# A change to a kernel

A Trainium2 kernel in Tile for eight cores. Each change is traced through the code before it is run; then its result is given, and at the end why.

## The inputs

From the reference program:

~~~python
kernel_name = 'mk_xattn_ffn_d2_seqx_r4_952b55'
~~~

The reference program's inputs, by name, type and shape, before any split over the cores:

~~~text
x: bfloat16 [8, 256, 256]
ctx_1024: bfloat16 [8, 256, 256]
L0_ffn_w_gate: bfloat16 [768, 256]
L0_ffn_w_up: bfloat16 [768, 256]
L0_ffn_w_down: bfloat16 [256, 768]
L1_xattn_Wq: bfloat16 [256, 256]
L1_xattn_bq: bfloat16 [256]
L1_xattn_Wk: bfloat16 [256, 256]
L1_xattn_bk: bfloat16 [256]
L1_xattn_Wv: bfloat16 [256, 256]
L1_xattn_bv: bfloat16 [256]
L1_xattn_Wo: bfloat16 [256, 256]
L1_xattn_bo: bfloat16 [256]
L1_ffn_W1: bfloat16 [8, 256, 512]
L1_ffn_b1: bfloat16 [8, 512]
L1_ffn_W2: bfloat16 [8, 512, 256]
L1_ffn_b2: bfloat16 [8, 256]
L1_ffn_Wr: bfloat16 [256, 8]
L1_ffn_br: bfloat16 [8]
~~~

## The kernel

This version passes the check below. Parts that the changes do not touch are left out, as marked.

~~~python
from concourse import mybir
import numpy as np
import ml_dtypes
BF = mybir.dt.bfloat16
F = mybir.dt.float32
I16 = mybir.dt.int16
I32 = mybir.dt.int32
U16 = mybir.dt.uint16
ALU = mybir.AluOpType
AX = mybir.AxisListType
ACT = mybir.ActivationFunctionType
CORES = ("core_a", "core_b", "hbm")
QMAX = 32767.0
NEG = -1.0e30
BOUND2 = 57600.0
def input_shard_spec():
    return {
        "x": (CORES, None, None),
        "ctx_1024": (CORES, None, None),
        "L0_ffn_w_gate": (CORES, None),
        "L0_ffn_w_up": (CORES, None),
        "L0_ffn_w_down": (CORES, None),
    }
def _mask():
    m = np.full((32, 32), NEG, np.float32)
    for s in range(2):
        for q in range(16):
            for k in range(q + 1):
                m[s * 16 + q, s * 16 + k] = 0.0
    return np.tile(m, (4, 8)).astype(ml_dtypes.bfloat16)
def _consts(nc):
    ident = nc.inline_tensor(np.eye(128, dtype=np.float32).astype(ml_dtypes.bfloat16), name="c_ident")
    identf = nc.inline_tensor(np.eye(128, dtype=np.float32), name="c_identf")
    mask = nc.inline_tensor(_mask(), name="c_mask")
    sel = np.zeros((2, 2, 128), np.float32)
    sel[0, 0] = 1
    sel[1, 1] = 1
    sel = nc.inline_tensor(sel, name="c_sel")
    blk = nc.inline_tensor(np.repeat(np.eye(4, dtype=np.float32), 32, axis=0).astype(ml_dtypes.bfloat16), name="c_blk")
    desc = nc.inline_tensor(np.tile(np.arange(8, 0, -1, dtype=np.float32), (128, 2)), name="c_desc")
    return ident, identf, mask, sel, desc, blk
def kernel(tc, ins, outs):
    nc = tc.nc
    out = outs[0]
    mm = nc.tensor.matmul
    V = nc.vector
    A = nc.scalar
    P = nc.gpsimd
    x, ctx = ins["x"], ins["ctx_1024"]
    c_ident, c_identf, c_mask, c_sel, c_desc, c_blk = _consts(nc)
    E = mybir.EngineType
# ... lines 52 to 57 left out
    ):
        def sb(shape, dt, name):
            return sp.tile(shape, dt, name=name)
        def ps2(dt=F):
            return pp2.tile([128, 2, 512 if dt is F else 1024], dt, name="w2b", tag="w2b")
        def ps1(dt=F):
            return pp1.tile([128, 512 if dt is F else 1024], dt, name="w1b", tag="w1b")
        xt = sb([128, 2, 256], BF, "xt")
        ct = sb([128, 2, 272], BF, "ct")
        ident = sb([128, 128], BF, "ident")
# ... lines 68 to 70 left out
        identf = sb([128, 128], F, "identf")
        sel = sb([2, 2, 128], F, "sel")
        desc = sb([128, 2, 8], F, "desc")
        blk = sb([128, 4], BF, "blk")
# ... lines 75 to 80 left out
        b1 = sb([32, 128], BF, "b1")
        b2 = sb([8, 256], BF, "b2")
        w1 = sb([128, 8, 2, 512], BF, "w1")
        w2 = sb([128, 8, 4, 256], BF, "w2")
        ones = sb([128, 512], BF, "ones")
        mhalf = sb([128, 2, 1], F, "mhalf")
        xn0 = sb([128, 2, 272], BF, "xn0")
# ... lines 88 to 98 left out
        V.memset(gst[:], 0.0)
        def load(eng, dst, src):
            eng.dma_start(out=dst, in_=src)
        S = nc.sync
# ... lines 103 to 105 left out
        load(A, wraw[:, 0], ins["L0_ffn_w_up"][:, :])
        load(S, wraw[:, 1], ins["L0_ffn_w_gate"][:, :])
        load(S, wraw[0:96, 2], ins["L0_ffn_w_down"].rearrange("o (q c) -> q o c", q=3))
        load(S, mask[:], c_mask[:])
        for i in range(4):
            base = (i % 2) * 128 + (i // 2) * 64
            load(S, vA[:, :, i, 0:16], ctx[0, base : base + 64, :].rearrange("(g s) (h d) -> (s h) g d", s=8, d=16))
        for n, nm in enumerate(("Wq", "Wk", "Wv", "Wo")):
            load(S, wx[:, n], ins["L1_xattn_" + nm].rearrange("(t p) c -> p t c", p=128))
        load(S, identf[:], c_identf[:])
        load(S, sel[:], c_sel[:])
        load(S, blk[:], c_blk[:])
        for n, nm in enumerate(("bq", "bk")):
            load(S, bst[:, n], ins["L1_xattn_" + nm].rearrange("(o c) -> o c", o=1))
        for n, nm in enumerate(("bv", "bo")):
            load(S, bvo[:, n], ins["L1_xattn_" + nm].rearrange("(o c) -> o c", o=1))
        load(S, desc[:].rearrange("p a b -> p (a b)"), c_desc[:])
        load(S, wr[:], ins["L1_ffn_Wr"].rearrange("(k p) e -> p k e", p=128))
        load(S, br[:], ins["L1_ffn_br"].rearrange("(o c) -> o c", o=1))
        load(S, b1[:], ins["L1_ffn_b1"].rearrange("e (k f) -> (e k) f", f=128))
        load(S, b2[:], ins["L1_ffn_b2"][:, :])
        for h in range(2):
            load(S, w1[:, 4 * h : 4 * h + 4].rearrange("p e k f -> p (e k) f"), ins["L1_ffn_W1"][4 * h : 4 * h + 4].rearrange("e (k p) f -> p (e k) f", p=128))
            load(S, w2[:, 4 * h : 4 * h + 4].rearrange("p e k f -> p (e k) f"), ins["L1_ffn_W2"][4 * h : 4 * h + 4].rearrange("e (k p) f -> p (e k) f", p=128))
        gu_all = sb([128, 4, 8, 96], BF, "gu_all")
        dn_all = sb([128, 6, 8, 32], BF, "dn_all")
        evs = [sb([2, 8, 1], F, f"ev{r}") for r in range(4)]
# ... lines 133 to 137 left out
        ) as cc:
            def bcast(dst, src, sem, pat):
                cc.remote_dma_broadcast_einops(dst, src, remote_sem=cc.sems[sem], repeat=pat)
                cc.wait_inc(cc.sems[sem], 16, acquire=[dst])
            def warm(n):
                w = ps1()
                for _ in range(n):
                    mm(w[:, 0:256], lhsT=ident[:], rhs=ones[:, 0:256], start=True, stop=True)
            def stats(src, tag):
                st = sb([128, 2, 6], F, "st" + tag)
                mv = sb([128, 2, 2], F, "mv" + tag)
                rs = sb([128, 2, 1], F, "rs" + tag)
                for t in range(2):
                    V.bn_stats(st[:, t], src[:, t])
                for t in range(2):
                    V.bn_aggr(mv[:, t], st[:, t])
                V.tensor_scalar(rs[:], mv[:, :, 1:2], 1e-5, None, ALU.add)
                P.tensor_tensor(rs[:], rs[:], mhalf[:], ALU.pow)
                return mv, rs
            def head_transpose(src, dst, engs):
                w = ps2()
                wv = w[:].rearrange("p b (h s) -> p (b h) s", s=64)
                for h in range(16):
                    for i in range(4):
                        mm(
                            wv[32 * i : 32 * i + 32, h],
                            lhsT=src[:, i % 2, 16 * h : 16 * h + 32],
                            rhs=ident[:, 64 * (i // 2) : 64 * (i // 2) + 64],
                            start=True, stop=True, tile_position=(0, 32 * i),
                        )
                for b, eng in enumerate(engs):
                    o = dst[:, :, 8 * b : 8 * b + 8].rearrange("p s h -> p h s")
                    if eng is V:
                        V.tensor_copy(o, wv[:, 8 * b : 8 * b + 8])
                    else:
                        A.copy(o, wv[:, 8 * b : 8 * b + 8])
            def transpose_tok(src, w):
                for k in range(2):
                    for t in range(2):
                        nc.tensor.transpose(w[:, 256 * k + 128 * t : 256 * k + 128 * t + 128], src[:, t, 128 * k : 128 * k + 128], ident[:])
            kT = sb([128, 64, 16], BF, "kT")
            qT = sb([128, 64, 16], BF, "qT")
            cT = sb([128, 2, 256], BF, "cT")
            head_transpose(ct, kT, (A, A))
            w = ps1(BF)
            transpose_tok(ct, w)
            A.copy(cT[:].rearrange("p k s -> p (k s)"), w[:, 0:512])
            mv0, rs0 = stats(xt[:], "0")
            wv3 = wraw[:].rearrange("p m (b k) -> p (m b) k", k=32)
            am = sb([96, 24], F, "am")
            V.tensor_reduce(am[:], wv3, AX.X, ALU.max, apply_absolute_value=True)
            for t in range(2):
                V.tensor_scalar(xn0[:, t, 0:256], xt[:, t], mv0[:, t, 0:1], rs0[:, t], ALU.subtract, ALU.mult)
            ws = sb([96, 24], F, "ws")
            V.tensor_scalar(ws[:], am[:], 1.0 / 7.0, 1e-12, ALU.mult, ALU.max)
            wri = sb([96, 24], F, "wri")
            V.reciprocal(wri[:], ws[:])
            wq = sb([96, 24, 32], F, "wq")
            P.tensor_tensor(wq[:], wv3, wri[:].unsqueeze(2).to_broadcast([96, 24, 32]), ALU.mult)
            P.memset(wqT[:], 0.0)
            head_transpose(xn0, qT, (V, A))
            PT = sb([128, 4, 8, 32], BF, "PT")
            nmx = sb([128, 4, 8], BF, "nmx")
            pe = sb([128, 4, 8, 32], BF, "pe")
            sps = [ps1() for _ in range(4)]
            wi = sb([96, 24, 32], I16, "wi")
            wc = sb([96, 24, 32], F, "wc")
            wd = sb([96, 24, 32], BF, "wd")
            def scores(i):
                s = sps[i]
                for j in range(4):
                    mm(
                        s[32 * j : 32 * j + 32, 0:256],
                        lhsT=ident[32 * i : 32 * i + 32, 32 * i : 32 * i + 32],
                        rhs=mask[32 * i : 32 * i + 32, :],
                        start=True, stop=False, tile_position=(32 * i, 32 * j), skip_group_check=True,
                    )
                for g in range(8):
                    for j in range(4):
                        cols = slice(g * 8 + 2 * j, g * 8 + 2 * j + 2)
                        mm(
                            s[32 * j : 32 * j + 32, 32 * g : 32 * g + 32],
                            lhsT=qT[32 * i : 32 * i + 16, cols, :].rearrange("p s h -> p (s h)"),
                            rhs=kT[32 * i : 32 * i + 16, cols, :].rearrange("p s h -> p (s h)"),
                            start=False, stop=False, tile_position=(32 * i, 32 * j), skip_group_check=True,
                        )
                V.tensor_reduce(nmx[:, i], s[:, 0:256].rearrange("p (g k) -> p g k", k=32), AX.X, ALU.max, negate=True)
            def soft(i):
                s = sps[i]
                mm(
                    s[:, 0:256].rearrange("p (g k) -> p g k", k=32), lhsT=ident[:],
                    rhs=nmx[:, i].unsqueeze(2).to_broadcast([128, 8, 32]), start=False, stop=True, skip_group_check=True,
                )
                A.activation(pe[:, i].rearrange("p g k -> p (g k)"), s[:, 0:256], ACT.Exp, scale=0.25)
            def ptrans(i):
                V.transpose(PT[:, i].rearrange("p g k -> p (g k)"), pe[:, i].rearrange("p g k -> p (g k)"))
            def av(i):
                for g in range(8):
                    for j in range(4):
                        mm(
                            ops[j // 2][32 * i : 32 * i + 32, j % 2, 32 * g : 32 * g + 32],
                            lhsT=vA[32 * j : 32 * j + 32, g, i, :],
                            rhs=PT[32 * j : 32 * j + 32, i, g, :],
                            start=True, stop=True, tile_position=(32 * j, 32 * i),
                        )
# ... lines 243 to 263 left out
            wT = sb([128, 3, 2, 96], BF, "wT")
            wTp = ps1(BF)
            for m in range(3):
                for k in range(2):
                    nc.tensor.transpose(wTp[:, (2 * m + k) * 96 : (2 * m + k) * 96 + 96], wdv[:, m, k], ident[0:96, 0:96])
            oT = sb([128, 16, 8, 4, 2], BF, "oT")
            for j in range(4):
                src = ops[j // 2][:, j % 2, 0:256].rearrange("p (g s q) -> p g s q", g=8, s=2)
                dst = oT[:, :, :, j, :].rearrange("p q g s -> p g s q")
                if j % 2:
                    A.copy(dst, src)
                else:
                    V.tensor_copy(dst, src)
            A.copy(wT[:].rearrange("p m k i -> p (m k i)"), wTp[:, 0:576])
            bcast(gu_all[:], wT[:, 0:2].rearrange("p m k i -> p (m k) i"), 0, "R p k i -> S p k R i")
            bcast(dn_all[:], wT[:, 2].rearrange("p k (q o) -> p (k q) o", q=3), 1, "R p k i -> S p k R i")
# ... lines 280 to 299 left out
            b1T = sb([128, 32], F, "b1T")
            KT = sb([128, 4, 256], BF, "KT")
            bcol = sb([128, 2, 4], F, "bcol")
            bvT = sb([128, 2], BF, "bvT")
            bob = sb([128, 256], F, "bob")
            k2m = sb([4, 1], F, "k2m")
            def prep_w(n):
                w = ps1(BF)
                transpose_tok(wx[:, n], w)
                if n < 2:
                    A.copy(wqT[:, n, :, :, 0:16], w[:, 0:512].rearrange("p (k h d) -> p k h d", k=2, d=16))
                else:
                    A.copy(wvoT[:, n - 2], w[:, 0:512].rearrange("p (k c) -> p k c", k=2))
            def prep_bias():
                w = ps1()
                for n in range(2):
                    for hg in range(4):
                        mm(w[:, 4 * n + hg : 4 * n + hg + 1], lhsT=bqk[:, n, 4 * hg : 4 * hg + 4].rearrange("p h d -> p (h d)"), rhs=ones[0:1, 0:1], start=True, stop=True)
                for k in range(2):
                    mm(w[:, 8 + k : 9 + k], lhsT=bvo[0:1, 0, 128 * k : 128 * k + 128], rhs=ones[0:1, 0:1], start=True, stop=True)
                A.copy(bcol[:].rearrange("p n g -> p (n g)"), w[:, 0:8])
                A.copy(bvT[:], w[:, 8:10])
            def proj(dst_ps, n, src, hg):
                o = dst_ps[:, 256 * (hg % 2) : 256 * (hg % 2) + 256]
                for k in range(2):
                    mm(o, lhsT=wqT[:, n, k, 4 * hg : 4 * hg + 4].rearrange("p h d -> p (h d)"), rhs=src[:, k], start=(k == 0), stop=(k == 1))
                return o
            def prep_kv():
                for hp in range(2):
                    w = ps1()
                    o = [proj(w, 1, cT, hg) for hg in (2 * hp, 2 * hp + 1)]
                    for b in range(2):
                        hg = 2 * hp + b
                        A.activation(KT[:, hg], o[b], ACT.Identity, bias=bcol[:, 1, hg : hg + 1])
                w = ps1()
                for t in range(2):
                    for k in range(2):
                        mm(w[:, 256 * t : 256 * t + 256], lhsT=cT[:, k, 128 * t : 128 * t + 128], rhs=wvoT[:, 0, k], start=(k == 0), stop=(k == 1))
                A.copy(V1[:, :, :, 0:16], w[:].rearrange("p (t h d) -> p t h d", t=2, d=16))
            def prep_o():
                prep_w(3)
                w = ps1(BF)
                nc.tensor.transpose(w[:, 0:32], b1[:], ident[0:32, 0:32])
                A.copy(b1T[:], w[:, 0:32])
                w = ps1()
                mm(w[:, 0:256], lhsT=ones[0:1, 0:128], rhs=bvo[:, 1], start=True, stop=False)
                for k in range(2):
                    mm(w[:, 0:256], lhsT=bvT[:, k : k + 1].to_broadcast([128, 128]), rhs=wvoT[:, 1, k], start=False, stop=(k == 1))
                A.copy(bob[:], w[:, 0:256])
            def norm2(src, dst, tag):
                sq = sb([128, 4, 256], BF, "sq" + tag)
                V.tensor_tensor(sq[:], src[:], src[:], ALU.mult)
                w = ps2()
                for b in range(2):
                    mm(w[0:4, b], lhsT=blk[:], rhs=sq[:, 2 * b : 2 * b + 2].rearrange("p g s -> p (g s)"), start=True, stop=True)
                V.tensor_reduce(dst[:], w[0:4].rearrange("p b f -> p (b f)"), AX.X, ALU.max)
            prep_bias()
            prep_w(1)
            prep_w(2)
            prep_w(0)
            prep_kv()
            def send_max(loc, n, r):
                tp = ps2()
                nc.tensor.transpose(tp[0:n, 0, 0:128], loc[:], identf[:])
                V.tensor_reduce(gst[0:n, r : r + 1], tp[0:n, 0, 0:128], AX.X, ALU.max)
                bcast(evs[r][:], gst[:, r : r + 1], 2 + r, "R p f -> S p R f")
            def recv_max(n, r, floor):
                gp = ps2()
                for f in range(n):
                    mm(gp[:, 0, 8 * f : 8 * f + 8], lhsT=sel[:, f], rhs=evs[r][:].rearrange("p r f -> p (r f)"), start=True, stop=True)
                u = sb([128, n], F, f"gu{r}")
                inv = sb([128, n], F, f"gi{r}")
                junk = sb([128, 8 * n], F, f"gj{r}")
                for f in reversed(range(n)):
                    V.tensor_scalar(junk[:, 8 * f : 8 * f + 8], gp[:, 0, 8 * f : 8 * f + 8], 1.0 / QMAX, floor, ALU.mult, ALU.max, accum_out=u[:, f : f + 1])
                V.reciprocal(inv[:], u[:])
                return u, inv
            def floor_over(s, tag):
                f = sb([128, 1], F, "fl" + tag)
                V.reciprocal(f[:], s)
                V.tensor_scalar(f[:], f[:], 1e-12, None, ALU.mult)
                return f[:]
# ... lines 382 to 385 left out
            am1 = sb([128, 2], F, "am1")
            V.tensor_reduce(am1[:], yc[:], AX.X, ALU.max, apply_absolute_value=True)
            lm = sb([128, 1], F, "lm0")
            lj = sb([128, 2], F, "lj0")
            V.tensor_tensor_reduce(lj[:], am1[:], rs1[:].rearrange("p t o -> p (t o)"), 1.0, 0.0, ALU.mult, ALU.max, accum_out=lm[:])
            send_max(lm, 1, 0)
            xn1 = sb([128, 2, 256], F, "xn1")
            for t in range(2):
                V.tensor_scalar(xn1[:, t], yc[:, t], rs1[:, t], None, ALU.mult)
            xp = ps1()
            for t in range(2):
                for k in range(2):
                    nc.tensor.transpose(xp[:, 256 * k + 128 * t : 256 * k + 128 * t + 128], xn1[:, t, 128 * k : 128 * k + 128], identf[:])
            norm2(KT, k2m, "k")
            prep_o()
            s1, i1 = recv_max(1, 0, 1e-12)
            xi = sb([128, 2, 256], I16, "xi")
            xq = sb([128, 2, 256], BF, "xq")
            V.tensor_scalar(xi[:, 0], xp[:, 0:256], i1[:], None, ALU.mult)
            A.activation(xi[:, 1], xp[:, 256:512], ACT.Copy, scale=i1[:])
            for k in range(2):
                V.tensor_copy(xq[:, k], xi[:, k])
            fl2 = floor_over(s1[:], "2")
            guv = gu_all[:].rearrange("p (m k) r i -> p m k (r i)", m=2)
            p01 = [[ps1(), ps1()] for _ in range(2)]
            p2 = ps2()
            def piece(m, p):
                return p01[p][m][:] if p < 2 else p2[:, m]
            lp = sb([128, 2, 3], F, "lp")
            for p in range(3):
                for m in range(2):
                    for c in (2 * p, 2 * p + 1):
                        for k in range(2):
                            mm(piece(m, p)[:, 256 * (c % 2) : 256 * (c % 2) + 256], lhsT=guv[:, m, k, 128 * c : 128 * c + 128], rhs=xq[:, k], start=(k == 0), stop=(k == 1))
                    if p < 2:
                        V.tensor_reduce(lp[:, m, p : p + 1], piece(m, p), AX.X, ALU.max, apply_absolute_value=True)
            for m in range(2):
                V.tensor_reduce(lp[:, m, 2:3], piece(m, 2), AX.X, ALU.max, apply_absolute_value=True)
            lg = sb([128, 2], F, "lg")
            V.tensor_reduce(lg[:], lp[:], AX.X, ALU.max)
            send_max(lg, 2, 1)
            u2, i2 = recv_max(2, 1, fl2)
            nu = sb([128, 3, 512], I16, "nu")
            ng = sb([128, 3, 512], I16, "ng")
            th = sb([128, 3, 512], F, "th")
# ... lines 431 to 456 left out
            for p in range(3):
                if p == 1:
                    A.activation(nf[:, p], ff[:, p], ACT.Copy, scale=i3[:])
                else:
                    V.tensor_scalar(nf[:, p], ff[:, p], i3[:], None, ALU.mult)
                V.tensor_tensor(ff[:, p], nf[:, p], nu[:, p], ALU.mult)
                V.tensor_reduce(l4[:, p : p + 1], ff[:, p], AX.X, ALU.max, apply_absolute_value=True)
            l4m = sb([128, 1], F, "l4m")
            V.tensor_reduce(l4m[:], l4[:], AX.X, ALU.max)
            warm(16)
            send_max(l4m, 1, 3)
            r4 = sb([128, 1], F, "r4")
            V.scalar_tensor_tensor(r4[:], u3[:], r3[:], s2[:, 0:1], ALU.mult, ALU.mult)
            fl4 = floor_over(r4[:], "4")
            warm(12)
            u4, i4 = recv_max(1, 3, fl4)
            no = sb([128, 3, 512], I16, "no")
            nob = sb([128, 6, 256], BF, "nob")
            V.tensor_scalar(no[:, 0], ff[:, 0], i4[:], None, ALU.mult)
            A.activation(no[:, 1], ff[:, 1], ACT.Copy, scale=i4[:])
            V.tensor_copy(nob[:, 0:2], no[:, 0].rearrange("p (c s) -> p c s", c=2))
            V.tensor_scalar(no[:, 2], ff[:, 2], i4[:], None, ALU.mult)
            V.tensor_copy(nob[:, 2:4], no[:, 1].rearrange("p (c s) -> p c s", c=2))
            V.tensor_copy(nob[:, 4:6], no[:, 2].rearrange("p (c s) -> p c s", c=2))
# ... lines 481 to 490 left out
            warm(16)
            xn2 = sb([128, 2, 256], BF, "xn2")
            mv2, rs2 = stats(x2[:], "2")
            x2b = sb([128, 2, 256], F, "x2b")
            for t in range(2):
                V.tensor_tensor(x2b[:, t], x2[:, t], bob[:], ALU.add)
            for t in range(2):
                V.tensor_scalar(xn2[:, t], x2[:, t], mv2[:, t, 0:1], rs2[:, t], ALU.subtract, ALU.mult)
            xT2 = sb([128, 2, 256], BF, "xT2")
            w = ps1(BF)
            transpose_tok(xn2, w)
            A.copy(xT2[:, 0], w[:, 0:256])
            V.tensor_copy(xT2[:, 1], w[:, 256:512])
            Qa = sb([128, 4, 256], BF, "Qa")
            for hp in range(2):
                w = ps1()
                o = [proj(w, 0, xT2, hg) for hg in (2 * hp, 2 * hp + 1)]
                V.tensor_scalar(Qa[:, 2 * hp], o[0], bcol[:, 0, 2 * hp : 2 * hp + 1], None, ALU.add)
                A.activation(Qa[:, 2 * hp + 1], o[1], ACT.Identity, bias=bcol[:, 0, 2 * hp + 1 : 2 * hp + 2])
            On = sb([128, 2, 256], BF, "On")
            rcd = sb([128, 2, 16], F, "rcd")
            q2m = sb([4, 1], F, "q2m")
            flag = sb([1, 1], I32, "flag")
            nd = [ps1(), ps1()]
            ndv = [n_[:, 0:272].rearrange("p (t h d) -> p t h d", t=2, d=17) for n_ in nd]
            tiles = {}
            def st(n):
                hg, hp = n // 2, n % 2
                s = ps2()
                for kt in range(2):
                    for h4 in (2 * hp, 2 * hp + 1):
                        mm(
                            s[:, h4 % 2, 256 * kt : 256 * kt + 256],
                            lhsT=KT[32 * h4 : 32 * h4 + 32, hg, 128 * kt : 128 * kt + 128],
                            rhs=Qa[32 * h4 : 32 * h4 + 32, hg, :],
                            start=True, stop=True, tile_position=(32 * h4, 0),
                        )
                px = rp.tile([128, 2, 2, 256], BF, name="pexp")
                A.activation(px[:].rearrange("p b k q -> p b (k q)"), s[:], ACT.Exp, scale=0.25)
                tiles[n] = px
            def pv(n):
                px = tiles.pop(n)
                for b in range(2):
                    for qt in range(2):
                        for kt in range(2):
                            mm(
                                ndv[n // 4][:, qt, (2 * n + b) % 8], lhsT=px[:, b, kt, 128 * qt : 128 * qt + 128],
                                rhs=V1[:, kt, 2 * n + b], start=(kt == 0), stop=(kt == 1),
                            )
            def normalize(half):
                hs = slice(8 * half, 8 * half + 8)
                for t in range(2):
                    V.reciprocal(rcd[:, t, hs], ndv[half][:, t, :, 16])
                    V.tensor_tensor(
                        On[:, t, 128 * half : 128 * half + 128].rearrange("p (h d) -> p h d", d=16), ndv[half][:, t, :, 0:16],
                        rcd[:, t, hs].unsqueeze(2).to_broadcast([128, 8, 16]), ALU.mult,
                    )
            def run(lo, hi):
                st(lo)
                for n in range(lo, hi):
                    if n + 1 < hi:
                        st(n + 1)
                    pv(n)
            def true_max():
                ngm = sb([128, 4, 2, 4, 32], BF, "ngm")
                P.memset(ngm[:], 0.0)
                for hg in range(4):
                    for hp in range(2):
                        s = ps2()
                        for h4 in (2 * hp, 2 * hp + 1):
                            for qt in range(2):
                                mm(
                                    s[:, h4 % 2, 256 * qt : 256 * qt + 256],
                                    lhsT=Qa[32 * h4 : 32 * h4 + 16, hg, 128 * qt : 128 * qt + 128],
                                    rhs=KT[32 * h4 : 32 * h4 + 16, hg, :],
                                    start=True, stop=True, tile_position=(32 * h4, 0),
                                )
                        V.tensor_reduce(
                            ngm[:, hg, :, 2 * hp : 2 * hp + 2, 16].rearrange("p q h -> p h q"),
                            s[:].rearrange("p b (q k) -> p b q k", q=2), AX.X, ALU.max, negate=True,
                        )
                    mp = ps1()
                    for qt in range(2):
                        mm(mp[:, 128 * qt : 128 * qt + 128], lhsT=ngm[:, hg, qt].rearrange("p h d -> p (h d)"), rhs=ident[:], start=True, stop=True)
                    V.tensor_tensor(Qa[:, hg], mp[:, 0:256], Qa[:, hg], ALU.add)
            norm2(Qa, q2m, "q")
            run(0, 2)
            fp = ps1()
            mm(fp[0:1, 0:1], lhsT=q2m[:], rhs=k2m[:], start=True, stop=True)
            V.tensor_scalar(flag[:], fp[0:1, 0:1], BOUND2, None, ALU.is_gt)
            run(2, 6)
            fv = nc.values_load(flag[0:1, 0:1], engines=[E.PE, E.DVE, E.Activation, E.Pool])
            with tc.If(fv != 0):
                true_max()
                run(0, 6)
            normalize(0)
            run(6, 8)
            normalize(1)
            OT = sb([128, 2, 256], BF, "OT")
            op = ps2()
            for k in range(2):
                w = ps1(BF)
                for t in range(2):
                    nc.tensor.transpose(w[:, 128 * t : 128 * t + 128], On[:, t, 128 * k : 128 * k + 128], ident[:])
                A.copy(OT[:, k], w[:, 0:256])
            for k in range(2):
                for t in range(2):
                    mm(op[:, t, 0:256], lhsT=OT[:, k, 128 * t : 128 * t + 128], rhs=wvoT[:, 1, k], start=(k == 0), stop=(k == 1))
            x3 = sb([128, 2, 256], F, "x3")
            for t in range(2):
                V.tensor_tensor(x3[:, t], op[:, t, 0:256], x2b[:, t], ALU.add)
            warm(14)
            xn3 = sb([128, 2, 256], BF, "xn3")
            mv3, rs3 = stats(x3[:], "3")
            for t in range(2):
                V.tensor_scalar(xn3[:, t], x3[:, t], mv3[:, t, 0:1], rs3[:, t], ALU.subtract, ALU.mult)
            xT3 = sb([128, 2, 256], BF, "xT3")
            w = ps1(BF)
            transpose_tok(xn3, w)
            A.copy(xT3[:, 0], w[:, 0:256])
            V.tensor_copy(xT3[:, 1], w[:, 256:512])
            hTs = [sb([128, 4, 256], BF, f"hT{e}") for e in range(8)]
            oh = sb([128, 2, 8], F, "oh")
            acc = sb([128, 2, 256], F, "acc")
            mine = sb([128, 2, 256], BF, "mine")
            ohb = sb([128, 2, 8], BF, "ohb")
            ohT = sb([8, 256], BF, "ohT")
            def router():
                rlp = ps1()
                rl = rlp[:, 0:16].rearrange("p (t e) -> p t e", t=2)
                for t in range(2):
                    mm(rl[:, t], lhsT=ones[0:1, 0:128], rhs=br[:], start=True, stop=False)
                    for k in range(2):
                        mm(rl[:, t], lhsT=xT3[:, k, 128 * t : 128 * t + 128], rhs=wr[:, k], start=False, stop=(k == 1))
                return rl
            def pick(rl):
                lmx = sb([128, 2, 1], F, "lmx")
                V.tensor_reduce(lmx[:], rl, AX.X, ALU.max)
                key = sb([128, 2, 8], F, "key")
                V.tensor_tensor(key[:], rl, lmx[:].to_broadcast([128, 2, 8]), ALU.is_equal)
                V.tensor_tensor(key[:], key[:], desc[:], ALU.mult)
                V.tensor_reduce(lmx[:], key[:], AX.X, ALU.max)
                V.tensor_tensor(oh[:], key[:], lmx[:].to_broadcast([128, 2, 8]), ALU.is_equal)
                V.tensor_copy(ohb[:], oh[:])
            def bias2():
                w = ps1(BF)
                for t in range(2):
                    nc.tensor.transpose(w[0:8, 128 * t : 128 * t + 128], ohb[:, t], ident[:])
                V.tensor_copy(ohT[:], w[0:8, 0:256])
            def bias2b():
                yb = ps1()
                for t in range(2):
                    mm(yb[:, 256 * t : 256 * t + 256], lhsT=ohT[:, 128 * t : 128 * t + 128], rhs=b2[:], start=True, stop=True)
                for t in range(2):
                    V.tensor_tensor(acc[:, t], yb[:, 256 * t : 256 * t + 256], x3[:, t], ALU.add)
            def up(e, nv):
                hpz = ps2()
                hvs = [hpz[:, f // 2, 256 * (f % 2) : 256 * (f % 2) + 256] for f in range(4)]
                for f in range(4):
                    for k in range(2):
                        mm(hvs[f], lhsT=w1[:, e, k, 128 * f : 128 * f + 128], rhs=xT3[:, k], start=(k == 0), stop=(k == 1))
                for f in range(4):
                    hv = hvs[f]
                    bias = b1T[:, 4 * e + f : 4 * e + f + 1]
                    if f < 4 - nv:
                        A.activation(hTs[e][:, f], hv, ACT.Relu, bias=bias)
                    else:
                        V.tensor_scalar(hTs[e][:, f], hv, bias, 0.0, ALU.add, ALU.max)
            def down(e, t):
                y = ps1()
                for f in range(4):
                    mm(y[:, 0:256], lhsT=hTs[e][:, f, 128 * t : 128 * t + 128], rhs=w2[:, e, f], start=(f == 0), stop=(f == 3))
                V.scalar_tensor_tensor((mine if e == 7 else acc)[:, t], y[:, 0:256], oh[:, t, e : e + 1], acc[:, t], ALU.mult, ALU.add)
            def emit(t):
                bcast(every[t][:], mine[:, t], 6 + t, "R p f -> S p R f")
                nc.sync.dma_start(out=out[:, 128 * t : 128 * t + 128, :].rearrange("r p c -> p r c"), in_=every[t][:])
            rl = router()
            up(0, 1)
            pick(rl)
            up(1, 1)
            bias2()
            up(2, 1)
            bias2b()
            for e in range(3, 8):
                down(e - 3, 0)
                up(e, 1)
            for e in range(5, 8):
                down(e, 0)
            emit(0)
            for e in range(8):
                down(e, 1)
            emit(1)
~~~

## The check

Each version is built for the chip and then run in the instruction-level simulator with its race detector on. The run must end, and the outputs must be finite and agree with the reference within bounds. A version can fail by a data race, a semaphore race, a deadlock, NaN or inf, wrong values, a read of memory that it has not written, or a refusal by the build. The simulator fills memory that was never written with NaN and refuses most reads of bytes that still belong to an earlier tile. Tile gives a tile its slot at its first write; tiles of one tag take their slots in the order in which the code first writes them, while other ready work may be reordered; a deadlock over slots is found when the kernel is built.

## Change 1, to the kernel above

~~~diff
--- before.py
+++ after.py
@@ -112,21 +112,27 @@
             load(S, vA[:, :, i, 0:16], ctx[0, base : base + 64, :].rearrange("(g s) (h d) -> (s h) g d", s=8, d=16))
         for n, nm in enumerate(("Wq", "Wk", "Wv", "Wo")):
             load(S, wx[:, n], ins["L1_xattn_" + nm].rearrange("(t p) c -> p t c", p=128))
+        def load1(e):
+            load(S, w1[:, e : e + 2].rearrange("p e k f -> p (e k) f"), ins["L1_ffn_W1"][e : e + 2].rearrange("e (k p) f -> p (e k) f", p=128))
+        def load2(eng, e):
+            load(eng, w2[:, e : e + 2].rearrange("p e k f -> p (e k) f"), ins["L1_ffn_W2"][e : e + 2].rearrange("e (k p) f -> p (e k) f", p=128))
+        load1(0)
         load(S, identf[:], c_identf[:])
         load(S, sel[:], c_sel[:])
         load(S, blk[:], c_blk[:])
+        load1(2)
         for n, nm in enumerate(("bq", "bk")):
             load(S, bst[:, n], ins["L1_xattn_" + nm].rearrange("(o c) -> o c", o=1))
         for n, nm in enumerate(("bv", "bo")):
             load(S, bvo[:, n], ins["L1_xattn_" + nm].rearrange("(o c) -> o c", o=1))
+        load1(4)
         load(S, desc[:].rearrange("p a b -> p (a b)"), c_desc[:])
         load(S, wr[:], ins["L1_ffn_Wr"].rearrange("(k p) e -> p k e", p=128))
         load(S, br[:], ins["L1_ffn_br"].rearrange("(o c) -> o c", o=1))
+        load1(6)
         load(S, b1[:], ins["L1_ffn_b1"].rearrange("e (k f) -> (e k) f", f=128))
         load(S, b2[:], ins["L1_ffn_b2"][:, :])
-        for h in range(2):
-            load(S, w1[:, 4 * h : 4 * h + 4].rearrange("p e k f -> p (e k) f"), ins["L1_ffn_W1"][4 * h : 4 * h + 4].rearrange("e (k p) f -> p (e k) f", p=128))
-            load(S, w2[:, 4 * h : 4 * h + 4].rearrange("p e k f -> p (e k) f"), ins["L1_ffn_W2"][4 * h : 4 * h + 4].rearrange("e (k p) f -> p (e k) f", p=128))
+        load2(S, 0)
         gu_all = sb([128, 4, 8, 96], BF, "gu_all")
         dn_all = sb([128, 6, 8, 32], BF, "dn_all")
         evs = [sb([2, 8, 1], F, f"ev{r}") for r in range(4)]
@@ -154,7 +160,7 @@
                 V.tensor_scalar(rs[:], mv[:, :, 1:2], 1e-5, None, ALU.add)
                 P.tensor_tensor(rs[:], rs[:], mhalf[:], ALU.pow)
                 return mv, rs
-            def head_transpose(src, dst, engs):
+            def head_transpose_k(src, dst):
                 w = ps2()
                 wv = w[:].rearrange("p b (h s) -> p (b h) s", s=64)
                 for h in range(16):
@@ -165,29 +171,48 @@
                             rhs=ident[:, 64 * (i // 2) : 64 * (i // 2) + 64],
                             start=True, stop=True, tile_position=(0, 32 * i),
                         )
-                for b, eng in enumerate(engs):
-                    o = dst[:, :, 8 * b : 8 * b + 8].rearrange("p s h -> p h s")
-                    if eng is V:
-                        V.tensor_copy(o, wv[:, 8 * b : 8 * b + 8])
-                    else:
-                        A.copy(o, wv[:, 8 * b : 8 * b + 8])
+                for b in range(2):
+                    A.copy(dst[:, 8 * b : 8 * b + 8], wv[:, 8 * b : 8 * b + 8])
+            def head_transpose_q(src, dst):
+                for b in range(2):
+                    w = ps1()
+                    wv = w[:].rearrange("p (h s) -> p h s", s=32)
+                    for h in range(16):
+                        for i in range(4):
+                            base = 64 * (i // 2) + 32 * b
+                            mm(
+                                wv[32 * i : 32 * i + 32, h],
+                                lhsT=src[:, i % 2, 16 * h : 16 * h + 32],
+                                rhs=ident[:, base : base + 32],
+                                start=True, stop=True, tile_position=(0, 32 * i),
+                            )
+                    (A.copy if b else V.tensor_copy)(dst[:, 32 * b : 32 * b + 32].rearrange("p s h -> p h s"), wv)
             def transpose_tok(src, w):
                 for k in range(2):
                     for t in range(2):
                         nc.tensor.transpose(w[:, 256 * k + 128 * t : 256 * k + 128 * t + 128], src[:, t, 128 * k : 128 * k + 128], ident[:])
-            kT = sb([128, 64, 16], BF, "kT")
+            def transpose_two(src, dst):
+                for k in range(2):
+                    w = ps1(BF)
+                    for t in range(2):
+                        nc.tensor.transpose(w[:, 128 * t : 128 * t + 128], src[:, t, 128 * k : 128 * k + 128], ident[:])
+                    if k:
+                        V.tensor_copy(dst[:, k], w[:, 0:256])
+                    else:
+                        A.copy(dst[:, k], w[:, 0:256])
+            kT = sb([128, 16, 64], BF, "kT")
             qT = sb([128, 64, 16], BF, "qT")
             cT = sb([128, 2, 256], BF, "cT")
-            head_transpose(ct, kT, (A, A))
+            head_transpose_k(ct, kT)
             w = ps1(BF)
             transpose_tok(ct, w)
             A.copy(cT[:].rearrange("p k s -> p (k s)"), w[:, 0:512])
             mv0, rs0 = stats(xt[:], "0")
+            for t in range(2):
+                V.tensor_scalar(xn0[:, t, 0:256], xt[:, t], mv0[:, t, 0:1], rs0[:, t], ALU.subtract, ALU.mult)
             wv3 = wraw[:].rearrange("p m (b k) -> p (m b) k", k=32)
             am = sb([96, 24], F, "am")
             V.tensor_reduce(am[:], wv3, AX.X, ALU.max, apply_absolute_value=True)
-            for t in range(2):
-                V.tensor_scalar(xn0[:, t, 0:256], xt[:, t], mv0[:, t, 0:1], rs0[:, t], ALU.subtract, ALU.mult)
             ws = sb([96, 24], F, "ws")
             V.tensor_scalar(ws[:], am[:], 1.0 / 7.0, 1e-12, ALU.mult, ALU.max)
             wri = sb([96, 24], F, "wri")
@@ -195,7 +220,7 @@
             wq = sb([96, 24, 32], F, "wq")
             P.tensor_tensor(wq[:], wv3, wri[:].unsqueeze(2).to_broadcast([96, 24, 32]), ALU.mult)
             P.memset(wqT[:], 0.0)
-            head_transpose(xn0, qT, (V, A))
+            head_transpose_q(xn0, qT)
             PT = sb([128, 4, 8, 32], BF, "PT")
             nmx = sb([128, 4, 8], BF, "nmx")
             pe = sb([128, 4, 8, 32], BF, "pe")
@@ -218,7 +243,7 @@
                         mm(
                             s[32 * j : 32 * j + 32, 32 * g : 32 * g + 32],
                             lhsT=qT[32 * i : 32 * i + 16, cols, :].rearrange("p s h -> p (s h)"),
-                            rhs=kT[32 * i : 32 * i + 16, cols, :].rearrange("p s h -> p (s h)"),
+                            rhs=kT[32 * i : 32 * i + 16, :, cols].rearrange("p h s -> p s h"),
                             start=False, stop=False, tile_position=(32 * i, 32 * j), skip_group_check=True,
                         )
                 V.tensor_reduce(nmx[:, i], s[:, 0:256].rearrange("p (g k) -> p g k", k=32), AX.X, ALU.max, negate=True)
@@ -270,7 +295,7 @@
             for j in range(4):
                 src = ops[j // 2][:, j % 2, 0:256].rearrange("p (g s q) -> p g s q", g=8, s=2)
                 dst = oT[:, :, :, j, :].rearrange("p q g s -> p g s q")
-                if j % 2:
+                if j // 2:
                     A.copy(dst, src)
                 else:
                     V.tensor_copy(dst, src)
@@ -337,22 +362,23 @@
                         mm(w[:, 256 * t : 256 * t + 256], lhsT=cT[:, k, 128 * t : 128 * t + 128], rhs=wvoT[:, 0, k], start=(k == 0), stop=(k == 1))
                 A.copy(V1[:, :, :, 0:16], w[:].rearrange("p (t h d) -> p t h d", t=2, d=16))
             def prep_o():
-                prep_w(3)
-                w = ps1(BF)
-                nc.tensor.transpose(w[:, 0:32], b1[:], ident[0:32, 0:32])
-                A.copy(b1T[:], w[:, 0:32])
-                w = ps1()
+                w = ps2(BF)
+                nc.tensor.transpose(w[:, 0, 0:32], b1[:], ident[0:32, 0:32])
+                A.copy(b1T[:], w[:, 0, 0:32])
+                w = ps2()[:, 0]
                 mm(w[:, 0:256], lhsT=ones[0:1, 0:128], rhs=bvo[:, 1], start=True, stop=False)
                 for k in range(2):
                     mm(w[:, 0:256], lhsT=bvT[:, k : k + 1].to_broadcast([128, 128]), rhs=wvoT[:, 1, k], start=False, stop=(k == 1))
                 A.copy(bob[:], w[:, 0:256])
-            def norm2(src, dst, tag):
+            def norm2(src, dst, tag, pool=None):
                 sq = sb([128, 4, 256], BF, "sq" + tag)
                 V.tensor_tensor(sq[:], src[:], src[:], ALU.mult)
-                w = ps2()
+                part = sb([4, 2], F, "sp" + tag)
                 for b in range(2):
-                    mm(w[0:4, b], lhsT=blk[:], rhs=sq[:, 2 * b : 2 * b + 2].rearrange("p g s -> p (g s)"), start=True, stop=True)
-                V.tensor_reduce(dst[:], w[0:4].rearrange("p b f -> p (b f)"), AX.X, ALU.max)
+                    w = ps1() if pool else ps2()[:, 0]
+                    mm(w[0:4, 0:512], lhsT=blk[:], rhs=sq[:, 2 * b : 2 * b + 2].rearrange("p g s -> p (g s)"), start=True, stop=True)
+                    V.tensor_reduce(part[:, b : b + 1], w[0:4, 0:512], AX.X, ALU.max)
+                V.tensor_reduce(dst[:], part[:], AX.X, ALU.max)
             prep_bias()
             prep_w(1)
             prep_w(2)
@@ -392,17 +418,19 @@
             xn1 = sb([128, 2, 256], F, "xn1")
             for t in range(2):
                 V.tensor_scalar(xn1[:, t], yc[:, t], rs1[:, t], None, ALU.mult)
-            xp = ps1()
+            xp = [ps1(), ps1()]
             for t in range(2):
                 for k in range(2):
-                    nc.tensor.transpose(xp[:, 256 * k + 128 * t : 256 * k + 128 * t + 128], xn1[:, t, 128 * k : 128 * k + 128], identf[:])
-            norm2(KT, k2m, "k")
-            prep_o()
+                    nc.tensor.transpose(xp[k][:, 128 * t : 128 * t + 128], xn1[:, t, 128 * k : 128 * k + 128], identf[:])
+            prep_w(3)
+            warm(3)
             s1, i1 = recv_max(1, 0, 1e-12)
             xi = sb([128, 2, 256], I16, "xi")
             xq = sb([128, 2, 256], BF, "xq")
-            V.tensor_scalar(xi[:, 0], xp[:, 0:256], i1[:], None, ALU.mult)
-            A.activation(xi[:, 1], xp[:, 256:512], ACT.Copy, scale=i1[:])
+            V.tensor_scalar(xi[:, 0], xp[0][:, 0:256], i1[:], None, ALU.mult)
+            A.activation(xi[:, 1], xp[1][:, 0:256], ACT.Copy, scale=i1[:])
+            for e in (2, 4, 6):
+                load2(A, e)
             for k in range(2):
                 V.tensor_copy(xq[:, k], xi[:, k])
             fl2 = floor_over(s1[:], "2")
@@ -424,6 +452,8 @@
             lg = sb([128, 2], F, "lg")
             V.tensor_reduce(lg[:], lp[:], AX.X, ALU.max)
             send_max(lg, 2, 1)
+            prep_o()
+            norm2(KT, k2m, "k")
             u2, i2 = recv_max(2, 1, fl2)
             nu = sb([128, 3, 512], I16, "nu")
             ng = sb([128, 3, 512], I16, "ng")
@@ -463,12 +493,12 @@
                 V.tensor_reduce(l4[:, p : p + 1], ff[:, p], AX.X, ALU.max, apply_absolute_value=True)
             l4m = sb([128, 1], F, "l4m")
             V.tensor_reduce(l4m[:], l4[:], AX.X, ALU.max)
-            warm(16)
+            warm(24)
             send_max(l4m, 1, 3)
             r4 = sb([128, 1], F, "r4")
             V.scalar_tensor_tensor(r4[:], u3[:], r3[:], s2[:, 0:1], ALU.mult, ALU.mult)
             fl4 = floor_over(r4[:], "4")
-            warm(12)
+            warm(3)
             u4, i4 = recv_max(1, 3, fl4)
             no = sb([128, 3, 512], I16, "no")
             nob = sb([128, 6, 256], BF, "nob")
@@ -497,23 +527,21 @@
             for t in range(2):
                 V.tensor_scalar(xn2[:, t], x2[:, t], mv2[:, t, 0:1], rs2[:, t], ALU.subtract, ALU.mult)
             xT2 = sb([128, 2, 256], BF, "xT2")
-            w = ps1(BF)
-            transpose_tok(xn2, w)
-            A.copy(xT2[:, 0], w[:, 0:256])
-            V.tensor_copy(xT2[:, 1], w[:, 256:512])
+            transpose_two(xn2, xT2)
             Qa = sb([128, 4, 256], BF, "Qa")
-            for hp in range(2):
-                w = ps1()
-                o = [proj(w, 0, xT2, hg) for hg in (2 * hp, 2 * hp + 1)]
-                V.tensor_scalar(Qa[:, 2 * hp], o[0], bcol[:, 0, 2 * hp : 2 * hp + 1], None, ALU.add)
-                A.activation(Qa[:, 2 * hp + 1], o[1], ACT.Identity, bias=bcol[:, 0, 2 * hp + 1 : 2 * hp + 2])
+            for hg in range(4):
+                o = proj(ps1(), 0, xT2, hg)
+                if hg % 2:
+                    A.activation(Qa[:, hg], o, ACT.Identity, bias=bcol[:, 0, hg : hg + 1])
+                else:
+                    V.tensor_scalar(Qa[:, hg], o, bcol[:, 0, hg : hg + 1], None, ALU.add)
             On = sb([128, 2, 256], BF, "On")
             rcd = sb([128, 2, 16], F, "rcd")
             q2m = sb([4, 1], F, "q2m")
             flag = sb([1, 1], I32, "flag")
             nd = [ps1(), ps1()]
             ndv = [n_[:, 0:272].rearrange("p (t h d) -> p t h d", t=2, d=17) for n_ in nd]
-            tiles = {}
+            pxs = [sb([128, 2, 2, 256], BF, f"pexp{n}") for n in range(8)]
             def st(n):
                 hg, hp = n // 2, n % 2
                 s = ps2()
@@ -525,11 +553,10 @@
                             rhs=Qa[32 * h4 : 32 * h4 + 32, hg, :],
                             start=True, stop=True, tile_position=(32 * h4, 0),
                         )
-                px = rp.tile([128, 2, 2, 256], BF, name="pexp")
+                px = pxs[n]
                 A.activation(px[:].rearrange("p b k q -> p b (k q)"), s[:], ACT.Exp, scale=0.25)
-                tiles[n] = px
             def pv(n):
-                px = tiles.pop(n)
+                px = pxs[n]
                 for b in range(2):
                     for qt in range(2):
                         for kt in range(2):
@@ -551,8 +578,8 @@
                     if n + 1 < hi:
                         st(n + 1)
                     pv(n)
+            ngm = sb([128, 4, 2, 4, 32], BF, "ngm")
             def true_max():
-                ngm = sb([128, 4, 2, 4, 32], BF, "ngm")
                 P.memset(ngm[:], 0.0)
                 for hg in range(4):
                     for hp in range(2):
@@ -573,18 +600,35 @@
                     for qt in range(2):
                         mm(mp[:, 128 * qt : 128 * qt + 128], lhsT=ngm[:, hg, qt].rearrange("p h d -> p (h d)"), rhs=ident[:], start=True, stop=True)
                     V.tensor_tensor(Qa[:, hg], mp[:, 0:256], Qa[:, hg], ALU.add)
-            norm2(Qa, q2m, "q")
-            run(0, 2)
+            st(0)
+            st(1)
+            norm2(Qa, q2m, "q", ps1)
+            pv(0)
+            st(2)
             fp = ps1()
             mm(fp[0:1, 0:1], lhsT=q2m[:], rhs=k2m[:], start=True, stop=True)
             V.tensor_scalar(flag[:], fp[0:1, 0:1], BOUND2, None, ALU.is_gt)
-            run(2, 6)
+            pv(1)
+            st(3)
+            pv(2)
+            st(4)
+            pv(3)
+            normalize(0)
+            st(5)
+            pv(4)
             fv = nc.values_load(flag[0:1, 0:1], engines=[E.PE, E.DVE, E.Activation, E.Pool])
             with tc.If(fv != 0):
                 true_max()
-                run(0, 6)
-            normalize(0)
-            run(6, 8)
+                run(0, 4)
+                normalize(0)
+                st(4)
+                st(5)
+                pv(4)
+            st(6)
+            pv(5)
+            st(7)
+            pv(6)
+            pv(7)
             normalize(1)
             OT = sb([128, 2, 256], BF, "OT")
             op = ps2()
@@ -605,10 +649,7 @@
             for t in range(2):
                 V.tensor_scalar(xn3[:, t], x3[:, t], mv3[:, t, 0:1], rs3[:, t], ALU.subtract, ALU.mult)
             xT3 = sb([128, 2, 256], BF, "xT3")
-            w = ps1(BF)
-            transpose_tok(xn3, w)
-            A.copy(xT3[:, 0], w[:, 0:256])
-            V.tensor_copy(xT3[:, 1], w[:, 256:512])
+            transpose_two(xn3, xT3)
             hTs = [sb([128, 4, 256], BF, f"hT{e}") for e in range(8)]
             oh = sb([128, 2, 8], F, "oh")
             acc = sb([128, 2, 256], F, "acc")
@@ -633,48 +674,47 @@
                 V.tensor_tensor(oh[:], key[:], lmx[:].to_broadcast([128, 2, 8]), ALU.is_equal)
                 V.tensor_copy(ohb[:], oh[:])
             def bias2():
-                w = ps1(BF)
+                w = ps2(BF)[:, 0]
                 for t in range(2):
                     nc.tensor.transpose(w[0:8, 128 * t : 128 * t + 128], ohb[:, t], ident[:])
                 V.tensor_copy(ohT[:], w[0:8, 0:256])
             def bias2b():
-                yb = ps1()
+                yb = ps2()[:, 0]
                 for t in range(2):
                     mm(yb[:, 256 * t : 256 * t + 256], lhsT=ohT[:, 128 * t : 128 * t + 128], rhs=b2[:], start=True, stop=True)
-                for t in range(2):
-                    V.tensor_tensor(acc[:, t], yb[:, 256 * t : 256 * t + 256], x3[:, t], ALU.add)
+                V.tensor_tensor(x3[:].rearrange("p t c -> p (t c)"), yb, x3[:].rearrange("p t c -> p (t c)"), ALU.add)
             def up(e, nv):
-                hpz = ps2()
-                hvs = [hpz[:, f // 2, 256 * (f % 2) : 256 * (f % 2) + 256] for f in range(4)]
+                hz = [ps1(), ps1()]
                 for f in range(4):
                     for k in range(2):
-                        mm(hvs[f], lhsT=w1[:, e, k, 128 * f : 128 * f + 128], rhs=xT3[:, k], start=(k == 0), stop=(k == 1))
+                        mm(hz[f // 2][:, 256 * (f % 2) : 256 * (f % 2) + 256], lhsT=w1[:, e, k, 128 * f : 128 * f + 128], rhs=xT3[:, k], start=(k == 0), stop=(k == 1))
                 for f in range(4):
-                    hv = hvs[f]
+                    hv = hz[f // 2][:, 256 * (f % 2) : 256 * (f % 2) + 256]
                     bias = b1T[:, 4 * e + f : 4 * e + f + 1]
-                    if f < 4 - nv:
+                    if f < 2 or not nv:
                         A.activation(hTs[e][:, f], hv, ACT.Relu, bias=bias)
                     else:
                         V.tensor_scalar(hTs[e][:, f], hv, bias, 0.0, ALU.add, ALU.max)
             def down(e, t):
-                y = ps1()
+                y = ps2()[:, 0]
                 for f in range(4):
                     mm(y[:, 0:256], lhsT=hTs[e][:, f, 128 * t : 128 * t + 128], rhs=w2[:, e, f], start=(f == 0), stop=(f == 3))
-                V.scalar_tensor_tensor((mine if e == 7 else acc)[:, t], y[:, 0:256], oh[:, t, e : e + 1], acc[:, t], ALU.mult, ALU.add)
+                V.scalar_tensor_tensor((mine if e == 7 else acc)[:, t], y[:, 0:256], oh[:, t, e : e + 1], (x3 if e == 0 else acc)[:, t], ALU.mult, ALU.add)
             def emit(t):
                 bcast(every[t][:], mine[:, t], 6 + t, "R p f -> S p R f")
                 nc.sync.dma_start(out=out[:, 128 * t : 128 * t + 128, :].rearrange("r p c -> p r c"), in_=every[t][:])
             rl = router()
-            up(0, 1)
+            up(0, 0)
             pick(rl)
             up(1, 1)
+            up(2, 0)
             bias2()
-            up(2, 1)
+            up(3, 1)
             bias2b()
-            for e in range(3, 8):
-                down(e - 3, 0)
-                up(e, 1)
-            for e in range(5, 8):
+            for e in range(4, 8):
+                down(e - 4, 0)
+                up(e, e % 2)
+            for e in range(4, 8):
                 down(e, 0)
             emit(0)
             for e in range(8):
~~~

### Trace

1. The diff, hunk by hunk.
 - Loads: `w1` in four pairs (`load1(0)`, 2, 4, 6) on `S`; `w2` pair 0 on `S`, pairs 2, 4, 6 later on `A`.
 - `head_transpose` splits into `_k` (one two-bank tile, `kT` now [128,16,64]) and `_q` (two one-bank tiles). `transpose_two` is new.
 - `xn0` is computed before `am`; the rhs of `scores` indexes the new `kT`.
 - The `oT` copies choose their engine by `j // 2`.
 - `prep_o` moves to tag w2b and loses `prep_w(3)`; `norm2` gets a `part` tile and a `pool` flag.
 - `xp` becomes two one-bank tiles; `prep_w(3)` and `warm(3)` stand there; `prep_o` and `norm2(KT)` move after `send_max(lg, 2, 1)`.
 - Warm counts change. `xT2`, `Qa`, `xT3` use one-bank tiles.
 - Eight `pxs` tiles replace the `rp` ring; `ngm` is created outside the `If`; the attention order is unrolled, with `normalize(0)` before and inside the `If`.
 - FFN: `up` uses w1b, `down`, `bias2`, `bias2b` use w2b; `x3` takes the bias and seeds `acc`.

2. Loads: is every expert written before its read? `w1[:, e:e+2]` for 0, 2, 4, 6 covers 0 to 7. `w2` gets 0:2 from `load2(S, 0)` and the rest from `for e in (2, 4, 6): load2(A, e)`. The (e k) extents are 2·2 = 4 for W1 and 2·4 = 8 for W2, equal on both sides. `down(2, 0)` comes far later in the code, and Tile makes the wait from the tile access. The three DMAs on `A` read no compute result. All experts have a writer.

3. `head_transpose_k`: `wv` is [128,16,64]. For b=0, `kT[:, 0:8]` is [128,8,64] against `wv[:, 0:8]`; for b=1, 8:16. Both copies are on `A`. Shapes agree.

4. `head_transpose_q`: the tile is 512 fp32, viewed as 16 heads of 32. i=0, b=0 gives `base` 0; i=1, b=1 gives 32; i=3, b=1 gives 96, ending at column 128. h=15 reads `src` columns 240:272, and `xn0` has 272; the pad columns' writer is in left-out lines and the old function read them too. Output goes to partitions 32i with `tile_position=(0, 32 * i)`, so the column tile matches the start partition. No sums are carried: each mm has start and stop. For b=0, dst is `qT[:, 0:32]` as [128,16,32]; for b=1, 32:64. V reads one bank and A another, so no shared bank between them.

5. `scores`: does the order of columns still match? lhsT flattens (s h) from `qT`; rhs is `kT[32i:32i+16, :, cols]` turned to p s h, so s is outer with step 1 and h inner with step 64. Trip g=0, j=0: cols 0:2, 32 columns (s, h), the old order. g=7, j=3: cols 62:64, within 64. Partition stays dim 0. The output slice is written flat, 32 columns, while the rhs is [16,2,16]; both name 32 elements per partition. The Trainium skill does not say that the written shapes must be equal, and streaming is by element. This remains a small build uncertainty, not a finding.

6. `oT`: all four j are copied; j=0,1 from `ops[0]` by V, j=2,3 from `ops[1]` by A. The engines read different tiles.

7. Slots of w1b. `p01` holds four, so at least four exist. Sequence around the change: `xp[0]`, `xp[1]`, the `prep_w(3)` tile, the `warm(3)` tile, then four `p01`. Could `p01` starve? `xp` is freed by the two `xi` instructions, which need `i1` from a w2b tile, not from w1b. The `prep_w` tile is freed by `A.copy`, the warm tile by its own matmuls. No cycle.

8. Slots of w2b while `p2` lives. `p2` holds one until left-out lines use it after `i2`. Then `tp` of `send_max`, the b1 tile, the bob tile, two `norm2` tiles and `gp` each need another. Each is freed by a copy or reduce (`A.copy(b1T…)`, `A.copy(bob…)`, the two reduces into `part`, `tensor_reduce` into `gst`) that depends on nothing behind `gp`. The old code already needed `tp` then `gp` beside `p2`. One remaining slot cycles, so no deadlock.

9. `prep_o` data: `wvoT[:, 1]` comes from `prep_w(3)`, where n − 2 = 1, earlier in the code; `bvT` from `prep_bias`; `b1` from a load. `b1T` is first read in `up`, `bob` in `x2b`, both later. `ps2(BF)` is 2·1024·2 bytes, the same two banks. The bob group starts once and accumulates over columns 0:256 with no other start in that bank. Holds.

10. `norm2`: each b makes 512 fp32, one bank; `part` is [4,2], both columns written before the last reduce. `dst` is still the max over both halves.

11. `xi`: `xp[0]` columns 0:128 and 128:256 are written for t=0,1; V reads `xp[0]`, A reads `xp[1]`. fp32 transposes into fp32 tiles. Complete.

12. `transpose_two`: k=0 by A, k=1 by V, each two 128-column transposes, 256 columns read. `Qa`: hg=1 gives `o` at 256:512 of its own tile, hg=2 at 0:256; all four hg are written. Even on V, odd on A, as before.

13. Attention before the `If`. st(0), st(1), `norm2` (two w1b tiles), pv(0) first writes `nd[0]`, then `fp`, and pv(4) first writes `nd[1]`. Live w1b tiles: at most `nd[0]`, `nd[1]` plus short ones. pv(0) to pv(3) write heads 0 to 7 of `nd[0]`, then `normalize(0)` reads them all. Column 16, the denominator, comes from `V1`'s last column, as before. Each head's kt=0, kt=1 pair is adjacent, so a later start in the bank interrupts no open sum.

14. The taken `If`: is anything stale left? `true_max` alters `Qa`; `run(0, 4)` redoes st and pv 0..3; `normalize(0)` rewrites `On`'s first half; st(4), st(5), pv(4) redo the rest computed early. Heads 0 and 1 of `nd[1]` restart with start=True. After it, st(6) uses the altered `Qa`, and pv(5) reads `pxs[5]`, valid on either path. pv(7) writes (14 + b) % 8 = 6, 7. `normalize(1)` follows. No stale piece.

15. Does an untaken `If` leave an unwritten read? `ngm` is read only inside `true_max`, after its memset. `pxs[0]` to `pxs[5]` are written outside first. No.

16. Space: `pxs` is 8·2048 = 16 KiB per partition, less the empty `rp` ring. The visible tiles come to some 150 KiB; the exact total cannot be formed.

17. FFN. `up`: A reads `hz[0]`, V reads `hz[1]` when nv is 1, otherwise A reads both. The router tile and two `hz` tiles fit in four, and `pick` frees the router's. Order: up 0..3, then `down(e - 4, 0)` and `up(e)` for 4..7, then `down(4..7, 0)`: every `hTs[e]` precedes its reader.

18. `bias2b` rewrites `x3` with `yb` + `x3` in place, whole [128,512], after `stats` and `xn3` have read it in code order. `down(0, t)` reads `x3[:, t]` and writes `acc[:, t]`; e=1..6 chain `acc`; e=7 writes `mine`. For t=1, `down(0, 1)` starts from `x3[:, 1]`. The bias is added once. One PSUM tensor per instruction, legal for V. `w[0:8, …]` from `ps2(BF)[:, 0]` has 1024 columns, ample.

19. Weighing: no fault was found. The riskiest new access is the strided three-level rhs from `kT`; it closes on `kT[32 * i : 32 * i + 16, :, cols].rearrange("p h s -> p s h")`, which gives the old column order. Next is the early `normalize(0)` with pv(4), closed by the redone block under `tc.If(fv != 0)`. The forecast is a pass, with the remaining doubt on build rules and left-out slot counts.

Verdict before the run: it passes the check (chance of passing: 82 in 100).

### Result

The version passed the check.

## Why change 1 passed

A near version read memory that it had not written, or went out of bounds:

~~~text
concourse.bass_interp.WorkerFailure: Worker process crashed during simulation: 1 (exit code 1), 2 (exit code 1), 3 (exit code 1), 4 (exit code 1), 5 (exit code 1), 6 (exit code 1), 7 (exit code 1), 8 (exit code 1)
Worker 1 raised RuntimeError: Attempt to read data for sbuf tensor pexp_1410 (id: 139) accessed memory that's potentially conflicting with
- pexp_1252 (line 556, id: 133)
(The other workers' errors are in this exception's `raised`, and on stderr.)
~~~

From that version to this one:

~~~diff
--- before.py
+++ after.py
@@ -542,5 +542,5 @@
             nd = [ps1(), ps1()]
             ndv = [n_[:, 0:272].rearrange("p (t h d) -> p t h d", t=2, d=17) for n_ in nd]
-            tiles = {}
+            pxs = [sb([128, 2, 2, 256], BF, f"pexp{n}") for n in range(8)]
             def st(n):
                 hg, hp = n // 2, n % 2
@@ -554,9 +554,8 @@
                             start=True, stop=True, tile_position=(32 * h4, 0),
                         )
-                px = rp.tile([128, 2, 2, 256], BF, name="pexp")
+                px = pxs[n]
                 A.activation(px[:].rearrange("p b k q -> p b (k q)"), s[:], ACT.Exp, scale=0.25)
-                tiles[n] = px
             def pv(n):
-                px = tiles.pop(n)
+                px = pxs[n]
                 for b in range(2):
                     for qt in range(2):
~~~

The risky place is the probability tile that crosses `tc.If(fv != 0)`. `st(5)` runs before the branch and again inside it, and `pv(5)` stands after the join. Which arm runs is known only at run time, so `pv(5)` must read one buffer that is written on both paths.

`pxs = [sb([128, 2, 2, 256], BF, f"pexp{n}") for n in range(8)]` gives that: `px = pxs[n]` names the same tile in both calls. Untaken, `pxs[5]` holds the exponentials from before the branch; taken, the arm overwrites them. `pxs[0]` to `pxs[4]` are read by their `pv` on the same side as their write.

The near version made a new `rp.tile(...)` in every `st`. Tracing goes through the arm's body, so `tiles[n] = px` for n = 5 replaced the earlier tile, and `tiles.pop(n)` after the join returned the arm's tile. If the arm is not taken, nothing writes that tile, and its slot still holds another. The message, a refused read of `pexp_1410` against `pexp_1252`, fits; that `pexp_1410` is the arm's n = 5 tile is not printed, but no other `pexp` tile is written in the arm and read after the join. The deciding rule, a refusal to read bytes that still belong to an earlier tile, is the check's; the rebinding is in the code.

`ngm` is safe because only `true_max` reads it, after its memset.

On a chip. No chip run of this version is shown, and a pass in the simulator leaves that open.

The trace in hindsight. Step 14 decided it: "pv(5) reads `pxs[5]`, valid on either path", with step 15 noting that `pxs[0]` to `pxs[5]` are written before the branch. Neither step asked what a fresh tile per call would have done, which is what the near run shows.

The recounts agree: eight `pxs` tiles of 2·2·256·2 = 2048 bytes make 16 KiB, and `pv(7)` writes heads 6 and 7 of `nd[1]`.

The pass settles step 5's doubt about the flat output against the three-level rhs, and the slot counts of steps 7 and 8, which rested on left-out pool lines. The total in step 16 was an estimate. The near version's refused read shows that there the arm was not taken, at least on worker 1's core, and `flag` is computed alike here, so step 14's taken path is likely untested.

To carry over. When work is moved across a run-time branch that may redo it, check that each tile read after the join is the same tile object on both paths, and not one that tracing the arm has rebound to a fresh allocation.
